# A change to a kernel

A Trainium2 kernel in raw Bass. Each change is traced through the code before it is run; then its result is given, and at the end why.

## The kernel

This version passes the check below. Parts that the changes do not touch are left out, as marked.

~~~python
from contextlib import ExitStack
import numpy as np
import concourse.bass as bass
from concourse import mybir
ALU = mybir.AluOpType
ACT = mybir.ActivationFunctionType
F32 = mybir.dt.float32
AX_X = mybir.AxisListType.X
P = 128
EPS = 1e-5
GROUP = 4
ONE = 1
TWO = 2
LAST_STAGE = 7
def wide(ap, axis, n):
    shape = list(ap.shape)
    shape[axis] = n
    return ap.broadcast_to(shape)
class Parts:
    pass
class Chain:
    def __init__(self, eng, sem, before=0, length=None):
        self.eng, self.sem, self.before, self.length, self.n = eng, sem, before, length, 0
    def __call__(self, ins):
        self.n += 1
        ins.then_inc(self.sem, 1)
        self.eng.wait_ge(self.sem, self.before + self.n)
    def close(self):
        assert self.length == self.n, (self.length, self.n)
def decoder(nc, d, out):
    B, T, D = d["x"].shape
    NG = B // GROUP
    GT = GROUP * T
    KD = D // P
    NKV = d["ctx_768"].shape[1]
    DC = d["ctx_768"].shape[2]
    KB = 125
    NJ = NKV // KB
    C1 = DC - P
    XH, XD = 16, D // 16
# ... lines 41 to 43 left out
    AH, AD = 8, 64
    E = 8
    SLOTS = 2 * P
    HALVES = (2 * B * T - E) // P + E
    PAIRED = HALVES // 2
    NT = PAIRED + E // 2
    ctx = ExitStack()
    with ctx:
# ... lines 52 to 54 left out
        def sem(name):
            stage_sems.append(nc.alloc_semaphore(name=name))
            return stage_sems[-1]
        counts = []
        def count(name, start=ONE):
            counts.append((sem(name), start))
# ... lines 61 to 71 left out
        psum = ctx.enter_context(nc.psum_tensor("banks", [P, 8, 512], F32))
        bank = [psum[:, i, :] for i in range(8)]
        x = sb("x_res", [T, B, D])
        mv = sb("x_mean_var", [T, B, 2])
        rstd = sb("x_rstd", [T, B])
        ident = sb("ident", [P, P])
        norm_tmp = sb("norm_tmp", [T, 3, B])
        stat6 = sb("stat6", [T, B, 6])
# ... lines 80 to 90 left out
        xa = []
# ... lines 92 to 100 left out
        xa[0].wo = sb("x0_wo", [P, KD, D])
        xa[0].bv = sb("x0_bv", [P, KD])
        xa[1].gb = sb("x1_gb", [P, 8])
        xa[1].b_wide = sb("x1_b_wide", [P, 4, P])
# ... lines 105 to 117 left out
        w.bq = first_stage("w_bq", [P, 4])
        w.bk = first_stage("w_bk", [P, 4])
        w.bv = first_stage("w_bv", [P, 4])
        w.bo = first_stage("w_bo", [T, D])
# ... lines 122 to 142 stand in the diff
            (w.ln_g[:], rows(d["L0_attn_ln_gamma"], T)),
            (w.ln_b[:], rows(d["L0_attn_ln_beta"], T)),
            (xa[0].wo[:], d["L0_xWo_T"].rearrange("(k p) n -> p k n", p=P)),
            (xa[0].bv[:], d["L0_xattn_bv"].rearrange("(k p) -> p k", p=P)),
            (xa[0].post[:], rows(d["L0_xattn_bo"], T)),
        ]
        later_loads = [
# ... lines 150 to 163 left out
            (w.ln_gb[:, 0:KD], cols(d["L1_attn_ln_g"], KD)),
            (w.ln_gb[:, KD:2 * KD], cols(d["L1_attn_ln_b"], KD)),
# ... lines 166 to 170 left out
            (xa[1].post[:], rows(d["L1_xattn_bv"], T)),
            (xa[1].gb[:, 0:KD], cols(d["L1_xattn_norm_g"], KD)),
            (xa[1].gb[:, KD:2 * KD], cols(d["L1_xattn_norm_b"], KD)),
            (xa[1].gb[:, 4:5], cols(d["L1_xattn_tnorm_g"][0:P], 1)),
            (xa[1].gb[0:C1, 5:6], d["L1_xattn_tnorm_g"][P:DC].rearrange("(p a) -> p a", a=1)),
            (xa[1].gb[:, 6:7], cols(d["L1_xattn_tnorm_b"][0:P], 1)),
            (xa[1].gb[0:C1, 7:8], d["L1_xattn_tnorm_b"][P:DC].rearrange("(p a) -> p a", a=1)),
# ... lines 178 to 208 stand in the diff
                made(pool.memset(ident[:], 0.0))
                made(pool.affine_select(out=ident[:], in_=ident[:], compare_op=ALU.not_equal, fill=1.0,
                                        base=0, pattern=[[-1, P]], channel_multiplier=1))
                for n in range(2):
# ... lines 213 to 237 stand in the diff
                pool.tensor_scalar(w.ln_b_wide[:, k, :], ident[:, 0:T], 0.0,
                                   w.ln_gb[:, KD + k:KD + k + 1], ALU.mult, ALU.add).then_inc(wide_ready, 1)
# ... lines 240 to 243 left out
        def fold_pe(pe, wide_ready, folded_ps):
            pe.wait_ge(later, later_n)
# ... lines 246 to 284 left out
        BY_HEAD = 2 * 2 * KD * 2
        def weight_by_head(act, i):
            n, k, h, query = i // 8, i // 4 % 2, i // 2 % 2, i % 2
            if i == 0:
                act.wait_ge(later, later_n)
                act.activation(xa[0].bq[:], xa[0].bq[:], ACT.Copy, scale=XD ** -0.5)
            src, dst = (xa[n].wq, xa[n].wqh) if query else (xa[n].wk, xa[n].wkh)
            parts = src[:, k, :].rearrange("c (p h d) -> c h d p", h=2, d=XD)
            act.activation(dst[:, k, h, :].rearrange("c (d p) -> c d p", d=XD), parts[:, h], ACT.Copy,
                           scale=XD ** -0.5 if query else 1.0)
# ... lines 295 to 303 left out
        def make_rstd_dve(dve, chain, std_ready, std_asked, stats, rs, tmp, double, six=None, width=D):
            if six is not None:
                mean_var(dve, chain, six, stats, tmp, width)
            chain(dve.tensor_scalar(tmp[:, 0, :], stats[:, :, 1], 1.0 + EPS if double else 1.0,
                                    EPS * EPS if double else EPS, ALU.mult, ALU.add))
            dve.sem_inc(std_asked, 1)
            dve.wait_ge(std_ready, 1)
            chain(dve.reciprocal(tmp[:, 2, :], tmp[:, 1, :]))
            chain(dve.tensor_tensor(tmp[:, 1, :], tmp[:, 2, :], tmp[:, 2, :], ALU.mult))
            chain(dve.tensor_tensor(tmp[:, 1, :], tmp[:, 1, :], tmp[:, 0, :], ALU.mult))
            chain(dve.tensor_scalar(tmp[:, 1, :], tmp[:, 1, :], -0.5, 1.5, ALU.mult, ALU.add))
            chain(dve.tensor_tensor(rs, tmp[:, 2, :], tmp[:, 1, :], ALU.mult))
        def make_rstd_act(act, std_ready, std_asked, tmp):
            act.wait_ge(std_asked, 1)
            act.activation(tmp[:, 1, :], tmp[:, 0, :], ACT.Sqrt).then_inc(std_ready, 1)
# ... lines 319 to 324 left out
        env = Parts()
        env.keep = keep
        env.nc, env.d, env.B, env.T, env.D, env.NG, env.GT, env.KD = (
            nc, d, B, T, D, NG, GT, KD)
        env.NKV, env.DC, env.KB, env.NJ, env.C1, env.XH, env.XD, env.AH = (
            NKV, DC, KB, NJ, C1, XH, XD, AH)
        env.AD, env.E, env.bank, env.x, env.mv, env.rstd, env.ident, env.norm_tmp = (
            AD, E, bank, x, mv, rstd, ident, norm_tmp)
        env.stat6, env.scratch, env.w, env.xa, env.sem, env.count, env.start_counts = (
            stat6, scratch, w, xa, sem, count, start_counts)
        env.psum, env.XU, env.SU, env.HALF = psum, XU, SU, HALF
        env.residual_stats, env.make_rstd_dve, env.make_rstd_act = (
            residual_stats, make_rstd_dve, make_rstd_act)
        env.k_halves = nc.dram_tensor("k_halves", [B, 2, 2, P, NKV + 1], F32, kind="Internal").ap()
        env.v_rows = nc.dram_tensor("v_rows", [B, P, NJ * XH * (XD + 1)], F32, kind="Internal").ap()
        env.q_halves = nc.dram_tensor("q_halves", [2, 2, 2, P, T], F32, kind="Internal").ap()
        env.x_rows = nc.dram_tensor("x_rows", [ONE + B * T, D], F32, kind="Internal").ap()
        env.y_rows = nc.dram_tensor("y_rows", [ONE + 2 * B * T + (NT + PAIRED) * P, D], F32, kind="Internal").ap()
        env.out = out
        env.cstat = cstat
        env.cmv, env.crstd, env.VH = cmv, crstd, XD + 1
# ... lines 346 to 351 stand in the diff
                  gated_attention, lambda e: cross_attention(e, 1), lambda e: experts(e, 1)]
        for stage in stages[:LAST_STAGE]:
            stage(env)
# ... lines 355 to 357 left out
def self_attention(e):
    nc, sem, bank, x, mv, rstd, ident, w = e.nc, e.sem, e.bank, e.x, e.mv, e.rstd, e.ident, e.w
    T, D, B, NG, GT, KD, H, HD = e.T, e.D, e.B, e.NG, e.GT, e.KD, e.AH, e.AD
    UNITS = GROUP * 2
    HU = H // 2
    SCORE = (0, 6)
    TURNED, PV = bank[2], bank[3]
    psum, PAIR = e.psum, 2
    JOB = (bank[4], bank[5])
# ... lines 367 to 369 left out
    OWN = {0: ("v", 2), 1: ("v", 3)}
    NEXT = {0: (("xT", 0),), 1: (("xT", 1),),
# ... lines 372 to 377 stand in the diff
            return st.enter_context(nc.sbuf_tensor(name, shape, F32))
        y_all, y_stat = e.keep.y, e.keep.y_stat
        xn = sb("sa_xn", [T, GROUP, D])
        xnT = sb("sa_xnT", [P, 2, KD, GT])
        qT = sb("sa_qT", [P, 2, 4, GT])
        kT = sb("sa_kT", [P, 2, 4, GT])
# ... lines 384 to 388 left out
        oT = sb("sa_oT", [P, 2, 4, T])
        crows = sb("sa_ctx_rows", [e.KB, CROWS, e.NJ, e.DC])
# ... lines 391 to 396 stand in the diff
        q_ps, k_ps = count("sa_q_ps"), count("sa_k_ps")
        q_ready, k_ready = count("sa_q_ready"), count("sa_k_ready")
# ... lines 399 to 409 left out
        c_loaded, c_read = [flag(f"sa_ctx_loaded{r}") for r in range(CROWS)], count("sa_ctx_read")
# ... lines 411 to 415 left out
        def unit(n):
            return divmod(n, UNITS)
        e.start_counts()
# ... lines 419 to 425 stand in the diff
                        sp.dma_start(crows[at, b % CROWS], rows_of[at]).then_inc(c_loaded[b % CROWS], 16)
            @block.tensor
            def _(pe):
                def job(g, j, n):
                    r = g % 2
                    to = JOB[n % 2]
# ... lines 432 to 438 left out
                    if j in ("q", "k"):
                        wt, done, ready, to = (w.q, q_ps, q_ready, JOB[0]) if j == "q" else \
# ... lines 441 to 443 left out
                        else:
                            pe.wait_ge(ready, ONE + g * 4 + n)
# ... lines 446 to 451 left out
                    if j == "v":
                        if n == 0:
                            pe.wait_ge(q_ready, ONE + g * 4 + 4)
                        elif n == 1:
                            pe.wait_ge(k_ready, ONE + g * 4 + 4)
# ... lines 457 to 464 left out
                def scores(g, u):
                    r = g % 2
                    s, part = divmod(u, 2)
                    if u == 0:
                        pe.wait_ge(q_ready, ONE + g * 4 + 4)
                        pe.wait_ge(k_ready, ONE + g * 4 + 4)
                    pe.wait_ge(shifted, ONE + least(g * UNITS + u - 1))
# ... lines 472 to 480 left out
                def turn_prob(g, u):
                    pe.wait_ge(weighed, ONE + g * UNITS + u + 1)
                    pe.wait_ge(pT_ready, ONE + g * UNITS + u)
# ... lines 484 to 486 left out
                def values(g, u):
                    r = g % 2
                    s, part = divmod(u, 2)
                    if part == 0:
                        pe.wait_ge(v_dve if s % 2 else v_act, ONE + g * 2 + s // 2 + 1)
                    pe.wait_ge(pT_ready, ONE + g * UNITS + u + 1)
                    pe.wait_ge(oT_ready, ONE + g * UNITS + u)
                    for i in range(PAIR):
                        for odd in range(2):
                            last = pe.matmul(PV[odd * HD:(odd + 1) * HD, i * T:(i + 1) * T],
                                             v[:, r, s, 2 * (PAIR * part + i) + odd, :],
                                             probT[:, u % 2, odd * PAIR + i, :], start=True, stop=True)
                    last.then_inc(pv_ps, 1)
                def project(g, s):
                    to = JOB[Y[s]]
                    if s == 3:
                        pe.wait_ge(v_dve, ONE + least(min(g + 1, NG - 1) * 2 + 1))
                    elif g + 1 < NG:
                        pe.wait_ge(k_ready if s == 2 else q_ready, ONE + (g + 1) * 4 + (1, 3, 4)[s])
                    pe.wait_ge(oT_ready, ONE + g * UNITS + 2 * s + 2)
                    pe.wait_ge(y_done, ONE + g * GROUP + s)
                    for k in range(4):
# ... lines 509 to 518 stand in the diff
                    turn_prob(g, u)
                    if n + 2 < NG * UNITS:
                        scores(*unit(n + 2))
# ... lines 522 to 525 left out
                        job(*j)
                    if u % 2 == 0 and n > 0:
                        project(*divmod(n // 2 - 1, GROUP))
# ... lines 529 to 535 stand in the diff
                        act.wait_ge(xT_ps, ONE + g * KD + n + 1)
                        act.wait_ge(v_ps, ONE + least((g - 1) * GROUP))
                        act.activation(xnT[:, r, n, :], JOB[n][:, 0:GT], ACT.Copy).then_inc(xT_ready, 1)
                    if j == "q":
                        act.wait_ge(q_ps, ONE + g * 4 + n + 1)
# ... lines 541 to 546 stand in the diff
                        act.activation(v[:, r, n, :, 0:HD], JOB[0][0:T, :].rearrange("t (h e) -> t h e", e=HD),
                                       ACT.Copy).then_inc(v_act, 1)
                def exp(g, u):
                    act.wait_ge(shifted, ONE + g * UNITS + u + 1)
                    act.activation(prob[:, u % 2], prob[:, u % 2], ACT.Exp, scale=HD ** -0.5).then_inc(exp_done, 1)
                def copy_probT(g, u):
                    act.wait_ge(pT_ps, ONE + g * UNITS + u + 1)
                    act.wait_ge(pv_ps, ONE + least(g * UNITS + u - 1))
                    act.activation(probT[:, u % 2].rearrange("t a b -> t (a b)"), TURNED[0:T, 0:HU * T],
                                   ACT.Copy).then_inc(pT_ready, 1)
                def copy_oT(g, u):
                    s, part = divmod(u, 2)
                    act.wait_ge(pv_ps, ONE + g * UNITS + u + 1)
                    act.wait_ge(y_ps, ONE + least(g * GROUP + s - 1))
# ... lines 561 to 566 stand in the diff
                for n in range(NG * UNITS):
                    g, u = unit(n)
                    if n > 0:
                        copy_oT(*unit(n - 1))
                    copy_probT(g, u)
                    if n + 2 < NG * UNITS:
# ... lines 573 to 585 stand in the diff
                    dve.tensor_scalar(xn[:, s, :], x[:, b, :], mv[:, b, 0:1], rstd[:, b:b + 1],
# ... lines 587 to 593 stand in the diff
                                          ALU.add).then_inc(k_ready, 1)
                    if j == "v" and n % 2 == 1:
                        dve.wait_ge(v_ps, ONE + g * GROUP + n + 1)
                        dve.wait_ge(pv_ps, ONE + least(g * UNITS - UNITS))
                        dve.tensor_copy(v[:, r, n, :, 0:HD], JOB[1][0:T, :].rearrange("t (h e) -> t h e", e=HD))\
                           .then_inc(v_dve, 1)
                def shift(g, u):
                    dve.wait_ge(s_ps, ONE + g * UNITS + u + 1)
# ... lines 602 to 605 left out
                    dve.wait_ge(mx_done, ONE + g * UNITS + u + 1)
                    dve.wait_ge(pT_ps, ONE + least(g * UNITS + u - 1))
                    dve.tensor_tensor(prob[:, u % 2].rearrange("t (o i) k -> t o i k", o=2), sc,
                                      wide(m4.unsqueeze(3), 3, T), ALU.subtract).then_inc(shifted, 1)
                def weigh(g, u):
                    dve.wait_ge(exp_done, ONE + g * UNITS + u + 1)
                    dve.tensor_reduce(total[:, u % 2, 0, :], prob[:, u % 2], AX_X, ALU.add).then_inc(summed, 1)
                    dve.wait_ge(summed, ONE + (g * UNITS + u) * 2 + 1)
                    dve.reciprocal(total[:, u % 2, 1, :], total[:, u % 2, 0, :]).then_inc(summed, 1)
                    dve.wait_ge(summed, ONE + (g * UNITS + u) * 2 + 2)
                    dve.tensor_tensor(prob[:, u % 2], prob[:, u % 2], wide(total[:, u % 2, 1, :].unsqueeze(2), 2, T),
                                      ALU.mult).then_inc(weighed, 1)
                def keep_y(g, s):
                    b = g * GROUP + s
                    dve.wait_ge(y_ps, ONE + b + 1)
                    dve.tensor_tensor(y_all[:, b, :], JOB[Y[s]][0:T, 0:D], w.bo[:], ALU.add).then_inc(y_done, 1)
                    dve.wait_ge(y_done, ONE + b + 1)
                    dve.memset(e.scratch[0:T, s % GROUP:s % GROUP + 1], 0.0)
                    dve.bn_stats(y_stat[:, b, :], y_all[:, b, :])
                def context_stats(g, s):
                    dve.wait_ge(c_loaded[s % CROWS], (g * (GROUP // CROWS) + s // CROWS) * 32 + 32)
                    dve.memset(e.scratch[:, s:s + 1], 0.0)
                    for j in range(e.NJ):
                        last = dve.bn_stats(e.cstat[:, (g * GROUP + s) * e.NJ + j, :], crows[:, s % CROWS, j, :])
# ... lines 630 to 641 stand in the diff
                    if u % 2 == 1 and n > 1:
                        keep_y(*divmod(n // 2 - 1, GROUP))
                    if n + 1 < NG * UNITS:
                        weigh(*unit(n + 1))
                    if n + 2 < NG * UNITS:
# ... lines 647 to 654 left out
def context_writer(e, layer, first, n, tag, sb):
    nc, sem, bank, ident, d = e.nc, e.sem, e.bank, e.ident, e.d
    H, HD, KB, NJ, NKV, DC, C1, VH = e.XH, e.XD, e.KB, e.NJ, e.NKV, e.DC, e.C1, e.VH
    D = e.D
# ... lines 659 to 662 left out
    TURNED = 4 if layer == 0 else 2
# ... lines 664 to 671 left out
    preset = sem(tag + "preset")
    ctx_loaded = [sem(f"{tag}ctx_loaded{r}") for r in range(LOADS)]
    k_stored, v_stored = [sem(tag + "k_even"), sem(tag + "k_odd")], [sem(tag + "v_even"), sem(tag + "v_odd")]
    cn_ready, cT_ps, cT_ready = e.count(tag + "cn_ready"), e.count(tag + "cT_ps"), e.count(tag + "cT_ready")
    k_ps, k_high, k_low = e.count(tag + "k_ps"), e.count(tag + "k_high"), e.count(tag + "k_low")
# ... lines 677 to 730 left out
    def project(pe, i):
# ... lines 732 to 735 left out
        for m in range(2):
# ... lines 737 to 740 left out
            last.then_inc(k_ps, 1)
        for js, to, done, ready in ((range(2), V01[i % 2], v01_ps, v01_ready),
                                    (range(2, NJ), V2[i % 2], v2_ps, v2_ready)):
            pe.wait_ge(ready, ONE + least(i - 1))
# ... lines 745 to 761 left out
    def copy_cT(act, i):
        for k in range(2):
            act.wait_ge(cT_ps, ONE + 2 * i + k + 1)
            act.wait_ge(v2_ps, ONE + least(i - 1))
            act.activation(ctxT[:, i % TURNED, k, :], TURN[k][:, 0:NKV], ACT.Copy).then_inc(cT_ready, 1)
    def scalar(act, i):
# ... lines 768 to 774 left out
        for m in range(2):
            act.wait_ge(k_ps, ONE + 2 * i + m + 1)
            if i >= 2:
                act.wait_ge(k_stored[i % 2], 16 * (i // 2))
            act.activation(halves[:, i % 2, m, 0, 0:NKV], KEYS[m][:, 0:NKV], ACT.Identity,
                           bias=a.bk[:, m:m + 1]).then_inc(k_high, 1)
# ... lines 781 to 823 left out
def project_context(e):
    nc, sem, bank = e.nc, e.sem, e.bank
    B = e.B
    with ExitStack() as st:
# ... lines 828 to 831 left out
        fold_chain, c_chain, c_asked, c_std = sem("p0_fold"), sem("p0_c_chain"), sem("p0_c_asked"), sem("p0_c_std")
        wide_ready, folded_ps = sem("p0_wide_ready"), sem("p0_folded_ps")
        y_asked, y_std, y_chain = sem("p0_y_asked"), sem("p0_y_std"), sem("p0_y_chain")
        factors_ready, moved, rested = sem("p0_factors_ready"), sem("p0_moved"), sem("p0_rested")
        y_all, y_mv, y_rstd, y_tmp, y_stat, coef = (
            e.keep.y, e.keep.y_mv, e.keep.y_rstd, e.keep.y_tmp, e.keep.y_stat, e.keep.coef)
        x, mv, rstd, w, NG = e.x, e.mv, e.rstd, e.w, e.NG
# ... lines 839 to 841 left out
        with nc.Block() as block:
            @block.sync
            def _(sp):
                c.sync(sp)
                c.stored(sp)
            @block.gpsimd
            def _(pool):
                e.fold_wide(pool, wide_ready)
            @block.tensor
            def _(pe):
                for i in range(B):
                    c.tensor(pe, i)
                    if i == FOLD:
                        e.fold_pe(pe, wide_ready, folded_ps)
            @block.scalar
            def _(act):
                def move(b):
                    act.activation(y_all[:, b, :], y_all[:, b, :], ACT.Identity, bias=coef[:, 2, b:b + 1],
                                   scale=y_rstd[:, b:b + 1]).then_inc(moved, 1)
                    act.activation(x[:, b, :], x[:, b, :], ACT.Identity, bias=coef[:, 1, b:b + 1],
                                   scale=coef[:, 0, b:b + 1]).then_inc(moved, 1)
                for i in range(B):
                    c.scalar(act, i)
                    if i == 0:
                        e.make_rstd_act(act, y_std, y_asked, y_tmp)
                    if i == MOVE:
                        act.wait_ge(factors_ready, 1)
                    if MOVE <= i < MOVE + B // 2:
                        move(2 * (i - MOVE))
                        move(2 * (i - MOVE) + 1)
                    if i == ASK:
                        e.make_rstd_act(act, c_std, c_asked, ctmp)
            @block.vector
            def _(dve):
                def factors():
                    chain = Chain(dve, y_chain)
# ... lines 878 to 896 left out
                for i in range(B):
# ... lines 898 to 903 left out
                    if i == ASK:
                        chain = Chain(dve, c_chain)
# ... lines 906 to 908 left out
def cross_attention(e, layer):
    nc, sem, psum, bank, x, mv, rstd, ident, d = e.nc, e.sem, e.psum, e.bank, e.x, e.mv, e.rstd, e.ident, e.d
    T, D, B, NG, KD, H, HD = e.T, e.D, e.B, e.NG, e.KD, e.XH, e.XD
    KB, NJ, NKV = e.KB, e.NJ, e.NKV
# ... lines 913 to 916 left out
    PV, JOB = bank[6], bank[7]
# ... lines 918 to 928 left out
    with ExitStack() as st:
# ... lines 930 to 933 left out
        def flag(name):
            return sem(n_ + name)
# ... lines 936 to 951 left out
        std_asked, std_ready, pre = flag("std_asked"), flag("std_ready"), flag("pre")
# ... lines 953 to 971 left out
        with nc.Block() as block:
# ... lines 973 to 1151 left out
            def _(act):
# ... lines 1153 to 1170 left out
                def copy_o4(g, u):
# ... lines 1172 to 1174 left out
                    act.activation(o4T[:, s % 2, q, :], PV[:, 0:T], ACT.Copy).then_inc(o4_ready, 1)
# ... lines 1176 to 1203 left out
            def _(pool):
                def make_diag(g, u):
                    pool.wait_ge(max_done, ONE + g * (2 * NU) + 2 * (u + 1))
                    pool.wait_ge(st_ps, ONE + since(g, NU * NJ, NJ * (u - RING + 1)))
                    pool.tensor_tensor(diag[:, u % RING], wide(ident[0:T, 0:T].unsqueeze(1), 1, HU),
                                      wide(mx[:, u % RING, :].unsqueeze(2), 2, T), ALU.mult).then_inc(diag_ready, 1)
                def add_post(g, s):
                    b = g * GROUP + s
                    pool.wait_ge(xn_ready, ONE + b + 1)
                    pool.tensor_tensor(x[:, b, :], x[:, b, :], a.post[:], ALU.add).then_inc(x_post, 1)
# ... lines 1214 to 1226 left out
            def _(dve):
                dve.memset(v[:, :, VROW:], 0.0).then_inc(made, 1)
                chain = Chain(dve, pre)
# ... lines 1230 to 1303 left out
def experts(e, layer):
    nc, sem, bank, x, mv, rstd, ident, d = e.nc, e.sem, e.bank, e.x, e.mv, e.rstd, e.ident, e.d
    T, D, B, NG, GT, KD, E = e.T, e.D, e.B, e.NG, e.GT, e.KD, e.E
# ... lines 1307 to 1313 left out
    NT, PAIRED = e.NT, e.PAIRED
# ... lines 1315 to 1318 left out
    PARTS = 4
    with ExitStack() as st:
# ... lines 1321 to 1324 left out
        def flag(name):
            return sem(n_ + name)
# ... lines 1327 to 1330 left out
        gate_loads, std_asked, std_ready, pre = flag("gate_loads"), flag("std_asked"), flag("std_ready"), flag("pre")
# ... lines 1332 to 1336 left out
        listed, x_loaded = flag("listed"), [flag("x_even"), flag("x_odd")]
# ... lines 1338 to 1360 left out
        with ExitStack() as inner:
# ... lines 1362 to 1388 left out
            per = 2 * B // PARTS
# ... lines 1390 to 1395 left out
            with nc.Block() as block:
                @block.sync
                def _(sp):
                    gate = d["L0_ffn_gate_w"] if layer == 0 else d["router_T"]
                    with nc.allow_non_contiguous_dma(reason="eight columns of the gate"):
                        sp.dma_start(gw[:], gate.rearrange("(k p) n -> p k n", p=P)).then_inc(gate_loads, 16)
                    if with_bias:
                        sp.dma_start(gb[:], d["L0_ffn_gate_b"].partition_broadcast(T)).then_inc(gate_loads, 16)
                    sp.wait_ge(const_made, 7)
                    sp.dma_start(e.x_rows[0:ONE], zero[:]).then_inc(rows_out, 16)
                    for g in range(NG):
                        sp.wait_ge(xn_ready, ONE + g * GROUP + GROUP)
                        sp.dma_start(e.x_rows[ONE + g * GT:ONE + (g + 1) * GT].rearrange("(s t) c -> t s c", t=T),
                                     xn[:, g * GROUP:(g + 1) * GROUP, :]).then_inc(rows_out, 16)
                    sp.wait_ge(owned, 1)
                    load_weights(sp, 0, 0)
                    sp.wait_ge(rows_out, 16 * (NG + 1))
                @block.gpsimd
                def _(pool):
                    made = Chain(pool, const_made)
                    made(pool.iota(iota_i[:], pattern=[[1, NI]], base=0, channel_multiplier=0))
                    made(pool.memset(ones[:], 1.0))
                    made(pool.memset(before[:], 1.0))
                    made(pool.affine_select(out=before[:], in_=before[:], compare_op=ALU.is_gt, fill=0.0,
                                            base=0, pattern=[[1, T]], channel_multiplier=-1))
                    made(pool.iota(row_i[:], pattern=[[B * T, 2], [T, B]], base=ONE, channel_multiplier=1))
                    made(pool.iota(spare_i[:], pattern=[[P, NQ]], base=ONE + 2 * B * T, channel_multiplier=1))
                    made(pool.memset(zero[:], 0.0))
                    pool.wait_ge(listed, 1)
                    pool.wait_ge(rows_out, 16 * (NG + 1))
                    for n in range(2):
                        for j in range(NS):
                            gather(pool, n, j)
                @block.tensor
                def _(pe):
# ... lines 1431 to 1461 left out
                    for n in range(2 * B):
                        part, m = divmod(n, per)
# ... lines 1464 to 1470 left out
                def _(act):
                    e.make_rstd_act(act, std_ready, std_asked, e.norm_tmp)
                    for g in range(NG):
                        for k in range(KD):
                            act.wait_ge(xT_ps, ONE + g * KD + k + 1)
                            if g >= 2:
                                act.wait_ge(logit_ps, ONE + g - 1)
                            act.activation(xTg[:, g % 2, k, :], bank[g % 2 * KD + k][:, 0:GT], ACT.Copy)\
                               .then_inc(xT_ready, 1)
                    act.wait_ge(exp_asked, 1)
                    act.activation(top[:, 2, :], top[:, 2, :], ACT.Exp).then_inc(exp_done, 1)
                @block.vector
                def _(dve):
                    chain = Chain(dve, pre)
# ... lines 1485 to 1638 left out
        with nc.Block() as block:
# ... lines 1640 to 1665 left out
            def _(sp):
                def weights(n, i, r):
                    sp.wait_ge(y_ready, TWO + n - 1)
                    load_weights(sp, n, r)
                def tile(n, i, r):
                    if after(n, i, r):
                        weights(*after(n, i, r))
                all_tiles(sp, tile)
# ... lines 1674 to 1707 left out
            def _(act):
# ... lines 1709 to 1714 left out
                def tile(n, i, r):
                    width = halves(n) * P
                    for f in range(NF):
                        act.wait_ge(up_ps, ONE + n * NF + f + 1)
                        act.wait_ge(down_ps, ONE + n)
                        if layer == 0:
                            act.activation(hT[:, f, 0:width], bank[1 + f % 3][:, 0:width], ACT.Gelu,
                                           bias=b1[:, r, f:f + 1]).then_inc(h_raw, 1)
# ... lines 1723 to 1729 left out
            def _(dve):
                def tile(n, i, r):
                    width = halves(n) * P
                    if layer == 1:
                        for f in range(NF):
                            dve.wait_ge(h_raw, ONE + n * NF + f + 1)
                            dve.tensor_tensor(hT[:, f, 0:width], hT[:, f, 0:width], hT[:, f, 0:width], ALU.mult)\
                               .then_inc(h_ready, 1)
                    dve.wait_ge(down_ps, ONE + n + 1)
                    dve.wait_ge(y_free, TWO + n - 1)
                    for j in range(halves(n)):
                        ps = bank[4 + 2 * r + j][:, 0:D]
                        if layer == 0:
                            last = dve.tensor_tensor(y[:, r, j, :], ps, b2[:, r, :], ALU.add)
                        else:
                            last = dve.tensor_copy(y[:, r, j, :], ps)
                    last.then_inc(y_ready, 1)
                all_tiles(dve, tile)
# ... lines 1748 to 1755 left out
        with nc.Block() as block:
            if layer == 0:
                @block.sync
                def _(sp):
                    late.sync(sp)
                    late.stored(sp)
                @block.tensor
                def _(pe):
                    for m in range(B):
                        late.tensor(pe, m)
                @block.scalar
                def _(act):
                    for m in range(B):
                        late.scalar(act, m)
            else:
                @block.sync
                def _(sp):
                    for g in range(NG):
                        sp.wait_ge(added, 2 * GROUP * (g + 1))
                        sp.dma_start(e.out[g * GROUP:(g + 1) * GROUP].rearrange("b t d -> t b d"),
                                     x[:, g * GROUP:(g + 1) * GROUP, :]).then_inc(out_stored, 16)
                    sp.wait_ge(out_stored, 16 * NG)
            @block.gpsimd
            def _(pool):
                if layer == 0:
                    late.first_loaded(pool)
                for g in range(NG):
                    if g >= RING:
                        pool.wait_ge(added, 2 * GROUP * (g - RING + 1))
                    for c in range(2):
                        first = ONE + c * (B * T) + g * GT
                        pool.dma_start(near[:, g % RING, c], e.y_rows[first:first + GT].rearrange(
                            "(s t) d -> t s d", t=T)).then_inc(collected[g % RING], 16)
            @block.vector
            def _(dve):
                link = Chain(dve, added)
                if layer == 0:
                    late.presets(dve)
                for b in range(B):
                    if layer == 0:
                        late.vector(dve, b)
                    g, s = divmod(b, GROUP)
                    dve.wait_ge(collected[g % RING], 32 * (g // RING + 1))
                    for c in range(2):
                        link(dve.scalar_tensor_tensor(out=x[:, b, :], in0=near[:, g % RING, c, s, :],
                                                      scalar=share[:, c, b:b + 1], in1=x[:, b, :], op0=ALU.mult,
                                                      op1=ALU.add))
                    if layer == 0:
                        e.residual_stats(dve, b)
def gated_attention(e):
    nc, sem, bank, x, mv, rstd, ident, w = e.nc, e.sem, e.bank, e.x, e.mv, e.rstd, e.ident, e.w
    T, D, B, NG, GT, KD = e.T, e.D, e.B, e.NG, e.GT, e.KD
    EE = 512
    NE = EE // P
    with ExitStack() as st:
# ... lines 1811 to 1814 left out
        def flag(name):
            return sem("ga_" + name)
# ... lines 1817 to 1822 left out
        qT, kT = sb("qT", [P, GT]), sb("kT", [P, GT])
# ... lines 1824 to 1826 left out
        asked1, std1, asked2, std2, pre = flag("asked1"), flag("std1"), flag("asked2"), flag("std2"), flag("pre")
# ... lines 1828 to 1838 left out
        with nc.Block() as block:
# ... lines 1840 to 1927 left out
            def _(act):
# ... lines 1929 to 1943 left out
                def silu_u(g, s):
                    act.wait_ge(u_ps, ONE + g * NE + s + 1)
                    act.wait_ge(h_ready, ONE + g * NE)
                    act.activation(uT[:, s, :], bank[6 + s % 2][:, 0:GT], ACT.Silu,
                                   bias=w.b_in_u[:, s:s + 1]).then_inc(u_ready, 1)
# ... lines 1949 to 1972 left out
            def _(pool):
                for g in range(NG):
                    pool.wait_ge(xn1_ready, ONE + g * GROUP + GROUP)
                    pool.tensor_tensor(xn1[:], xn1[:], wide(w.b_out[:].unsqueeze(1), 1, GROUP), ALU.add)\
                        .then_inc(xn1_based, 1)
# ... lines 1978 to 2069 left out
~~~

## The check

Each version is built for the chip and then run in the instruction-level simulator with its race detector on. The run must end, and the outputs must be finite and agree with the reference within bounds. A version can fail by a data race, a semaphore race, a deadlock, NaN or inf, wrong values, a read of memory that it has not written, or a refusal by the build. The simulator fills memory that was never written with NaN and refuses most reads of bytes that still belong to an earlier tile.

## Change 1, to the kernel above

~~~diff
--- before.py
+++ after.py
@@ -122,21 +122,23 @@
         w.ln_g = first_stage("w_ln_g", [T, D])
         w.ln_b = first_stage("w_ln_b", [T, D])
         XP = 4
-        x_loaded = [sem(f"x_loaded{i}") for i in range(XP)]
-        loads = sem("setup_loads")
+        x_loaded = [nc.alloc_semaphore(name=f"x_loaded{i}") for i in range(XP)]
+        qk_loaded = nc.alloc_semaphore(name="w_q_k_loaded")
+        wv_loaded = nc.alloc_semaphore(name="w_v_loaded")
+        loads = nc.alloc_semaphore(name="setup_loads")
         later = nc.alloc_semaphore(name="later_loads")
         const_ready = sem("const_ready")
-        fold_ps = sem("fold_ps")
         def cols(ap, k):
             return ap if k > 1 else ap.rearrange("(p k) -> p k", k=1)
         def rows(ap, parts):
             return ap.partition_broadcast(parts)
+        qk_loads = [
+            (w.q[:], d["L0_Wq"].rearrange("(k p) n -> p k n", p=P)),
+            (w.bq[:], cols(d["L0_bq"], 4)),
+            (w.k[:], d["L0_Wk"].rearrange("(k p) n -> p k n", p=P)),
+            (w.bk[:], cols(d["L0_bk"], 4)),
+        ]
         setup_loads = [
-            (w.q[:], d["L0_Wq"].rearrange("(k p) n -> p k n", p=P)),
-            (w.k[:], d["L0_Wk"].rearrange("(k p) n -> p k n", p=P)),
-            (w.bq[:], cols(d["L0_bq"], 4)),
-            (w.bk[:], cols(d["L0_bk"], 4)),
-            (w.v[:], d["L0_attn_W_v"].rearrange("(k p) n -> p k n", p=P)),
             (w.o[:], d["L0_attn_W_out"].rearrange("(k p) n -> p k n", p=P)),
             (w.bv[:], cols(d["L0_attn_b_v"], 4)),
             (w.bo[:], rows(d["L0_attn_b_out"], T)),
@@ -178,31 +180,40 @@
         ]
         head_biases = [(a, d[f"L{n}_xattn_b{q}"]) for n in range(2) for q, a in (("q", xa[n].bq), ("k", xa[n].bk))]
         turned_bias = nc.dram_tensor("biases_by_head", [len(head_biases), KD * P], F32, kind="Internal").ap()
-        bias_turned = sem("bias_turned")
+        bias_turned = nc.alloc_semaphore(name="bias_turned")
         later_n = 16 * (len(later_loads) + len(head_biases))
+        LATER = 3
         def residual_stats(dve, b, col=None):
             if col is not None:
                 dve.memset(scratch[0:T, col:col + 1], 0.0)
-            dve.bn_stats(stat6[:, b, :], x[:, b, :])
+            return dve.bn_stats(stat6[:, b, :], x[:, b, :])
+        def load_x(sp, i):
+            per = B // XP
+            sp.dma_start(x[:, i * per:(i + 1) * per, :],
+                         d["x"][i * per:(i + 1) * per].rearrange("b t d -> t b d")).then_inc(x_loaded[i], 16)
+        def load_setup(sp):
+            for dst, src in setup_loads:
+                sp.dma_start(dst, src, allow_slow_non_contiguous=True).then_inc(loads, 16)
+        def turn_biases(sp):
+            for i, (_, src) in enumerate(head_biases):
+                for h in range(2):
+                    sp.dma_start(turned_bias[i].rearrange("(d k p h) -> h d k p", d=XD, k=KD, h=2)[h],
+                                 src.rearrange("(p h d) k -> h d k p", h=2, d=XD)[h],
+                                 allow_slow_non_contiguous=True).then_inc(bias_turned, 16)
+        def load_turned(sp):
+            sp.wait_ge(bias_turned, 32 * len(head_biases))
+            for i, (dst, _) in enumerate(head_biases):
+                sp.dma_start(dst[:], turned_bias[i].rearrange("(q h) -> q h", h=2)).then_inc(later, 16)
+        def load_later(sp, part):
+            for dst, src in later_loads[part * LATER:(part + 1) * LATER]:
+                sp.dma_start(dst, src, allow_slow_non_contiguous=True).then_inc(later, 16)
         with nc.Block() as block:
             @block.sync
             def _(sp):
-                per = B // XP
-                for i in range(XP):
-                    sp.dma_start(x[:, i * per:(i + 1) * per, :],
-                                 d["x"][i * per:(i + 1) * per].rearrange("b t d -> t b d")).then_inc(x_loaded[i], 16)
-                for dst, src in setup_loads:
-                    sp.dma_start(dst, src, allow_slow_non_contiguous=True).then_inc(loads, 16)
-                for i, (_, src) in enumerate(head_biases):
-                    for h in range(2):
-                        sp.dma_start(turned_bias[i].rearrange("(d k p h) -> h d k p", d=XD, k=KD, h=2)[h],
-                                     src.rearrange("(p h d) k -> h d k p", h=2, d=XD)[h],
-                                     allow_slow_non_contiguous=True).then_inc(bias_turned, 16)
-                for dst, src in later_loads:
-                    sp.dma_start(dst, src, allow_slow_non_contiguous=True).then_inc(later, 16)
-                sp.wait_ge(bias_turned, 32 * len(head_biases))
-                for i, (dst, _) in enumerate(head_biases):
-                    sp.dma_start(dst[:], turned_bias[i].rearrange("(q h) -> q h", h=2)).then_inc(later, 16)
+                load_x(sp, 0)
+                for dst, src in qk_loads:
+                    sp.dma_start(dst, src, allow_slow_non_contiguous=True).then_inc(qk_loaded, 16)
+                sp.dma_start(w.v[:], d["L0_attn_W_v"].rearrange("(k p) n -> p k n", p=P)).then_inc(wv_loaded, 16)
             @block.gpsimd
             def _(pool):
                 made = Chain(pool, const_ready)
@@ -213,25 +224,19 @@
                     wt = xa[n]
                     made(pool.memset(wt.wk[C1:P, 1, :], 0.0))
                     made(pool.memset(wt.wv[C1:P, 1, :], 0.0))
-            @block.vector
-            def _(dve):
-                for b in range(B):
-                    if b % (B // XP) == 0:
-                        dve.wait_ge(x_loaded[b // (B // XP)], 16)
-                    residual_stats(dve, b)
-                dve.wait_ge(fold_ps, 1)
-                dve.tensor_tensor(w.bo[:], w.bo[:], bank[0][0:T, 0:D], ALU.add)
-                dve.tensor_tensor(xa[0].post[:], xa[0].post[:], bank[3][0:T, 0:D], ALU.add)
-            @block.tensor
-            def _(pe):
-                pe.wait_ge(loads, 16 * len(setup_loads))
-                for k in range(4):
-                    pe.matmul(bank[0][0:T, 0:D], wide(w.bv[:, k:k + 1], 1, T), w.o[:, k, :],
-                              start=(k == 0), stop=(k == 3))
-                for k in range(KD):
-                    last = pe.matmul(bank[3][0:T, 0:D], wide(xa[0].bv[:, k:k + 1], 1, T), xa[0].wo[:, k, :],
-                                     start=(k == 0), stop=(k == KD - 1))
-                last.then_inc(fold_ps, 1)
+        def attention_biases_pe(pe, banks, fold_ps):
+            pe.wait_ge(loads, 16 * len(setup_loads))
+            for k in range(4):
+                pe.matmul(banks[0][0:T, 0:D], wide(w.bv[:, k:k + 1], 1, T), w.o[:, k, :],
+                          start=(k == 0), stop=(k == 3))
+            for k in range(KD):
+                last = pe.matmul(banks[1][0:T, 0:D], wide(xa[0].bv[:, k:k + 1], 1, T), xa[0].wo[:, k, :],
+                                 start=(k == 0), stop=(k == KD - 1))
+            last.then_inc(fold_ps, 1)
+        def attention_biases_dve(dve, banks, fold_ps, folded):
+            dve.wait_ge(fold_ps, 1)
+            dve.tensor_tensor(w.bo[:], w.bo[:], banks[0][0:T, 0:D], ALU.add).then_inc(folded, 1)
+            dve.tensor_tensor(xa[0].post[:], xa[0].post[:], banks[1][0:T, 0:D], ALU.add).then_inc(folded, 1)
         def fold_wide(pool, wide_ready):
             pool.wait_ge(later, later_n)
             for k in range(KD):
@@ -346,6 +351,11 @@
         env.fold_wide, env.fold_pe, env.fold_dve, env.FOLDS = fold_wide, fold_pe, fold_dve, FOLDS
         env.weight_by_head, env.BY_HEAD = weight_by_head, BY_HEAD
         env.later, env.later_n = later, later_n
+        env.load_x, env.load_setup, env.load_later = load_x, load_setup, load_later
+        env.turn_biases, env.load_turned, env.XP = turn_biases, load_turned, XP
+        env.LATERS = -(-len(later_loads) // LATER)
+        env.x_loaded, env.qk_loaded, env.qk_n, env.wv_loaded = x_loaded, qk_loaded, 16 * len(qk_loads), wv_loaded
+        env.attention_biases_pe, env.attention_biases_dve = attention_biases_pe, attention_biases_dve
         env.SLOTS, env.NT, env.PAIRED = SLOTS, NT, PAIRED
         end_stage()
         stages = [self_attention, project_context, lambda e: cross_attention(e, 0), lambda e: experts(e, 0),
@@ -372,6 +382,8 @@
             2: (("q", 0), ("k", 0)), 3: (("q", 1), ("k", 1)), 4: (("q", 2), ("k", 2)), 5: (("q", 3), ("k", 3)),
             6: (("v", 0),), 7: (("v", 1),)}
     CROWS = 2
+    X0 = B // e.XP
+    BY_HEAD_AT = 5 * UNITS
     R16 = e.KB // 16 * 16
     with ExitStack() as st:
         def sb(name, shape):
@@ -391,6 +403,8 @@
         count, flag = e.count, sem
         std_asked, std_ready = flag("sa_std_asked"), flag("sa_std_ready")
         pre = flag("sa_pre")
+        rest_asked, rest_std, rest_pre = flag("sa_rest_asked"), flag("sa_rest_std"), flag("sa_rest_pre")
+        fold_ps, folded, x_stats = flag("sa_fold_ps"), flag("sa_folded"), flag("sa_x_stats")
         xn_ready = count("sa_xn_ready")
         xT_ps = count("sa_xT_ps")
         xT_ready = count("sa_xT_ready")
@@ -419,7 +433,17 @@
         with nc.Block() as block:
             @block.sync
             def _(sp):
+                for i in range(1, e.XP):
+                    e.load_x(sp, i)
+                    if i == 1:
+                        e.load_setup(sp)
                 for b in range(B):
+                    if CROWS <= b < CROWS + e.LATERS:
+                        e.load_later(sp, b - CROWS)
+                    if b == CROWS + e.LATERS:
+                        e.turn_biases(sp)
+                    if b == CROWS + e.LATERS + 2:
+                        e.load_turned(sp)
                     sp.wait_ge(c_read, ONE + least(b - CROWS + 1))
                     rows_of = e.d["ctx_768"][b].rearrange("(j p) c -> p j c", p=e.KB)
                     for at in (slice(0, R16), slice(R16, e.KB)):
@@ -509,10 +533,15 @@
                         last = pe.matmul(to[0:T, 0:D], oT[:, s % 2, k, :], w.o[:, k, :],
                                          start=(k == 0), stop=(k == 3))
                     last.then_inc(y_ps, 1)
+                pe.wait_ge(e.qk_loaded, e.qk_n)
                 for j in FIRST:
+                    if j == ("v", 0):
+                        pe.wait_ge(e.wv_loaded, 16)
                     job(0, *j)
                 scores(0, 0)
                 scores(0, 1)
+                e.attention_biases_pe(pe, (TURNED, PV), fold_ps)
+                pe.wait_ge(folded, 2)
                 for n in range(NG * UNITS):
                     g, u = unit(n)
                     jobs = jobs_of(g, u)
@@ -529,7 +558,8 @@
                 project(NG - 1, GROUP - 1)
             @block.scalar
             def _(act):
-                e.make_rstd_act(act, std_ready, std_asked, e.norm_tmp)
+                e.make_rstd_act(act, std_ready, std_asked, e.norm_tmp[:, :, 0:X0])
+                act.wait_ge(e.qk_loaded, e.qk_n)
                 def job(g, j, n):
                     r = g % 2
                     if j == "xT":
@@ -541,6 +571,10 @@
                         act.wait_ge(s_ps, ONE + least(g * UNITS - UNITS))
                         act.activation(qT[:, r, n, :], JOB[0][:, 0:GT], ACT.Identity,
                                        bias=w.bq[:, n:n + 1]).then_inc(q_ready, 1)
+                    if j == "k" and g == 0:
+                        act.wait_ge(k_ps, ONE + n + 1)
+                        act.activation(kT[:, 0, n, :], JOB[1][:, 0:GT], ACT.Identity,
+                                       bias=w.bk[:, n:n + 1]).then_inc(k_ready, 1)
                     if j == "v" and n % 2 == 0:
                         act.wait_ge(v_ps, ONE + g * GROUP + n + 1)
                         act.wait_ge(pv_ps, ONE + least(g * UNITS - UNITS))
@@ -561,6 +595,8 @@
                     act.activation(oT[:, s % 2, PAIR * part:PAIR * (part + 1), :].rearrange("p a b -> p (a b)"),
                                    PV[:, 0:PAIR * T], ACT.Copy).then_inc(oT_ready, 1)
                 for j in FIRST:
+                    if j == ("v", 0):
+                        e.make_rstd_act(act, rest_std, rest_asked, e.norm_tmp[:, :, X0:B])
                     job(0, *j)
                 exp(0, 0)
                 exp(0, 1)
@@ -573,13 +609,22 @@
                         exp(*unit(n + 2))
                     for j in jobs_of(g, u):
                         job(*j)
-                    if UNITS <= n < UNITS + e.BY_HEAD:
-                        e.weight_by_head(act, n - UNITS)
+                    if BY_HEAD_AT <= n < BY_HEAD_AT + e.BY_HEAD:
+                        e.weight_by_head(act, n - BY_HEAD_AT)
                 copy_oT(NG - 1, UNITS - 1)
             @block.vector
             def _(dve):
-                chain = Chain(dve, pre)
-                e.make_rstd_dve(dve, chain, std_ready, std_asked, mv, rstd[:], e.norm_tmp, False, e.stat6)
+                def stats(part):
+                    dve.wait_ge(e.x_loaded[part], 16)
+                    for b in range(part * X0, (part + 1) * X0):
+                        last = e.residual_stats(dve, b)
+                    last.then_inc(x_stats, 1)
+                def row_factors(chain, ready, asked, first, end):
+                    e.make_rstd_dve(dve, chain, ready, asked, mv[:, first:end], rstd[:, first:end],
+                                    e.norm_tmp[:, :, first:end], False, e.stat6[:, first:end])
+                stats(0)
+                dve.wait_ge(x_stats, 1)
+                row_factors(Chain(dve, pre), std_ready, std_asked, 0, X0)
                 def norm(g, s):
                     dve.wait_ge(xT_ps, ONE + g * KD)
                     b = g * GROUP + s
@@ -587,7 +632,7 @@
                                       ALU.subtract, ALU.mult).then_inc(xn_ready, 1)
                 def job(g, j, n):
                     r = g % 2
-                    if j == "k":
+                    if j == "k" and g > 0:
                         dve.wait_ge(k_ps, ONE + g * 4 + n + 1)
                         dve.wait_ge(s_ps, ONE + least(g * UNITS - UNITS))
                         dve.tensor_scalar(kT[:, r, n, :], JOB[1][:, 0:GT], w.bk[:, n:n + 1], None,
@@ -630,12 +675,17 @@
                     last.then_inc(c_read, 1)
                 for s in range(GROUP):
                     norm(0, s)
+                for part in range(1, e.XP):
+                    stats(part)
+                dve.wait_ge(x_stats, e.XP)
+                row_factors(Chain(dve, rest_pre), rest_std, rest_asked, X0, B)
                 for j in FIRST:
                     job(0, *j)
                 for s in range(GROUP):
                     norm(1, s)
                 shift(0, 0)
                 shift(0, 1)
+                e.attention_biases_dve(dve, (TURNED, PV), fold_ps, folded)
                 weigh(0, 0)
                 for n in range(NG * UNITS):
                     g, u = unit(n)
~~~

### Trace

1. The hunks, in order.
 - Setup semaphores: `x_loaded0..3`, `setup_loads` and `bias_turned` move from `sem(...)` to `nc.alloc_semaphore`; `w_q_k_loaded` and `w_v_loaded` are new; the setup `fold_ps` goes. Four loads move to `qk_loads`, and `w.v` gets its own.
 - Setup block: sync issues only `load_x(sp, 0)`, the q/k loads and `w.v`. Helpers wrap the rest. `residual_stats` returns its instruction.
 - The vector and tensor setup blocks become `attention_biases_dve` and `attention_biases_pe`, with banks passed in.
 - env gains names, `LATERS` among them.
 - self_attention: `X0`, `BY_HEAD_AT = 5 * UNITS`, six new flags.
 - Sync: the x parts 1..3 and the setup loads are issued ahead of its loop, the other remaining loads are threaded through it.
 - PE: waits on `qk_loaded` and `wv_loaded`, bias folding into banks 2 and 3, a wait on `folded`.
 - Act: two Sqrt handshakes, group 0's k jobs, a later `weight_by_head`.
 - DVE: row statistics in two portions, k jobs only for g > 0, bias adds after `shift(0, 1)`.

2. Setup block. Do transfers that outlive the block lose their semaphore at `end_stage()`? The list that `sem` fills is `stage_sems`; every transfer that can now cross the boundary counts on a semaphore allocated outside that list. `const_ready` stays in it, and each increment of it is waited on by the `made` chain. Closed.

3. x and its statistics. `stats(0)` waits `x_loaded[0] >= 16`, one DMA of 16. It runs b = 0..X0-1, and its last `bn_stats` increments `x_stats` to 1; DVE waits 1. The Trainium skill makes VectorE's queue strict FIFO but says a same-engine read after write needs a semaphore; `dve.wait_ge(x_stats, 1)` supplies it before `mean_var` reads `stat6`. Parts 1..3 raise the count to 2, 3, 4, and `e.XP` = 4 is awaited. Each part has its own x semaphore, so no transfer can fill in for another.

4. Row factors. Slices `[:, first:end]` of `mv`, `rstd`, `stat6` and the last axis of `norm_tmp` keep the ranks that `make_rstd_dve` indexes. Could columns 0..X0-1 still be missing when `norm(0, s)` runs? It touches b = 0..3, so X0 >= 4 is needed, hence B >= 16; B itself is not printed. The chain waits after its last product before the norm. `norm(1, s)` follows the second `row_factors`, so b = 4..7 and later are ready too. The two portions use separate semaphores for chain, asked and ready.

5. The second Sqrt handshake. DVE stops at `rest_std`; can Act reach it? Act runs `make_rstd_act(act, rest_std, rest_asked, ...)` just before `("v", 0)`. FIRST is left out; OWN gives v 2 and 3 and NEXT gives v 0 and 1 to the following group, so the first group's v 0 and 1 belong in FIRST. Before that point Act needs xT, q and possibly k from PE. PE needs `xn_ready` from `norm(0, s)`, already issued, and evacuations by Act alone, because k for g = 0 is now Act's. Had DVE kept those k jobs, they would lie behind `rest_std`; the printed `if j == "k" and g > 0` removes that. DVE in turn needs x parts 1..3, which sync issues with no wait ahead. No cycle.

6. `k_ready` now has two incrementing engines. Act takes it from ONE to ONE + 4 with `act.wait_ge(k_ps, ONE + n + 1)`. Can DVE's group 1 increment meet a wait meant for group 0? DVE needs `k_ps >= ONE + 5`, from a PE job in the main loop. PE passed `scores(0, 0)` first, which waits `k_ready >= ONE + 4`. All of Act's increments precede DVE's. The same path orders the writes of `kT`, whose slots 0 and 1 differ anyway; group 2 returns to slot 0 after `s_ps`.

7. Act's k operand: bank 5 source, `bias=w.bk[:, n:n + 1]` a per-partition column, SBUF result, Identity, the same form as the q job. Act waits `qk_loaded >= 64`, four transfers of 16. DVE reads `w.bk` for g > 0 without that wait; its `k_ps` wait descends from PE, which waits `e.qk_n` first. Closed.

8. `w.v` is awaited by PE before v 0; all later v jobs are on PE after it. `w.o` and the biases: `pe.wait_ge(loads, 16 * len(setup_loads))` counts exactly the shortened list, and `load_setup` issues that whole list. PE reads `w.o` in `project` only after that wait.

9. Bias folding in banks 2 and 3. These are TURNED and PV. Is either in use? PE has issued only FIRST (banks 4, 5) and two scores (`SCORE = (0, 6)`). It writes both groups with `start` on each first matmul, increments `fold_ps`, then waits `folded >= 2` before any `turn_prob` or `values`. DVE reads bank 2, then bank 3, each add incrementing `folded`. PE's completions are in order, so the increment on the last matmul covers both groups, and no bank has two engines at once.

10. Does DVE reach these adds? It passes v 1, `norm(1, s)` needing `xT_ps >= ONE + 2`, and two shifts needing scores issued before the folding. None depends on `folded`. Act's two `exp` calls only need `shifted`. Closed.

11. `w.bo` is written by DVE and later read in `keep_y` by the same engine with no direct wait. `keep_y` waits `y_ps >= ONE + b + 1`, and PE increments that only after `folded >= 2`. Ordered. DMA into `w.bo` and `xa[0].post` precedes the adds through `loads`, then `fold_ps`. `post` is next used in a later stage.

12. Sync's later transfers. Slices of 3 at b = 2..2 + LATERS - 1 cover the whole list, since LATERS rounds up. At most about 30 entries fit in the printed line numbers, so LATERS is near 10: `turn_biases` at b = 12, `load_turned` at b = 14 after `bias_turned >= 128` (8 transfers of 16). With B >= 16 those are reached, and `later` totals `later_n`. Waiting for the full sum makes the shared semaphore sound.

13. Can Act's wait on `later` at n = 40 block sync? Sync at b = 14 has passed `c_read >= ONE + 12`. DVE's placement of `context_stats` is left out; at four contexts per eight units, twelve are finished near n = 24. Act at n = 40 implies DVE has weighed nearly as far. No cycle at that rate.

14. `BY_HEAD_AT` = 40, and BY_HEAD = 8 * KD, where `i // 8` and `i // 4 % 2` imply KD = 2, so 16 calls, n = 40..55. They all run only if NG * 8 >= 56, so B >= 28. Is B that large? The input shape is not printed. `fold_wide`, `fold_pe` and stage one would use unprepared `wqh`/`wkh` if it were 16. `B // XP` and `B // GROUP` only require a multiple of four; B = 32 suits the printed schedule. This remains an assumption.

15. Other readers of later-loaded data: `fold_wide` and `fold_pe` wait `later_n`; the other stages follow the stage boundary after Act's wait. No new SBUF tensor appears. About fourteen more semaphores are alive in self_attention, eight of them lasting; the total cannot be formed.

16. Forecast. Every moved load has a counted wait ahead of its first reader, directly, through PE, or through Act's wait and the stage boundary. The riskiest access is the folding in banks 2 and 3, closed by `pe.wait_ge(folded, 2)`. What remains is the unprinted B for `BY_HEAD_AT` and the hidden FIRST and context placement. A pass is expected.

Verdict before the run: it passes the check (chance of passing: 80 in 100).

### Result

The version passed the check. It also gave the right result on a Trainium2 chip.

## Why change 1 passed

A near version failed with a data race:

~~~text
RaceCondition: Single-core race (core 0)
READ(stat6) without proper synchronization with prior op WRITE(stat6) which is DVE instruction #1, but this READ is only synchronized with DVE instructions through #0.
Prior Instruction I-2810 : DVE BNStats wait:S[x_loaded0]>=16 out=[dt.float32@stat6_set:[[192, 112], [1, 6]]] in=[dt.float32@x_res_set:[[8192, 112], [1, 256]]] 
Current Instruction I-2818 : DVE TensorTensor out=[dt.float32@norm_tmp_set:[[96, 112], [1, 8]]] in=[dt.float32@stat6_set+1:[[192, 112], [6, 8]], dt.float32@stat6_set+4:[[192, 112], [6, 8]]] op=AluOpType.add  update:S[sa_pre]++1
~~~

From that version to this one:

~~~diff
--- before.py
+++ after.py
@@ -187,5 +187,5 @@
             if col is not None:
                 dve.memset(scratch[0:T, col:col + 1], 0.0)
-            dve.bn_stats(stat6[:, b, :], x[:, b, :])
+            return dve.bn_stats(stat6[:, b, :], x[:, b, :])
         def load_x(sp, i):
             per = B // XP
@@ -405,5 +405,5 @@
         pre = flag("sa_pre")
         rest_asked, rest_std, rest_pre = flag("sa_rest_asked"), flag("sa_rest_std"), flag("sa_rest_pre")
-        fold_ps, folded = flag("sa_fold_ps"), flag("sa_folded")
+        fold_ps, folded, x_stats = flag("sa_fold_ps"), flag("sa_folded"), flag("sa_x_stats")
         xn_ready = count("sa_xn_ready")
         xT_ps = count("sa_xT_ps")
@@ -618,9 +618,11 @@
                     dve.wait_ge(e.x_loaded[part], 16)
                     for b in range(part * X0, (part + 1) * X0):
-                        e.residual_stats(dve, b)
+                        last = e.residual_stats(dve, b)
+                    last.then_inc(x_stats, 1)
                 def row_factors(chain, ready, asked, first, end):
                     e.make_rstd_dve(dve, chain, ready, asked, mv[:, first:end], rstd[:, first:end],
                                     e.norm_tmp[:, :, first:end], False, e.stat6[:, first:end])
                 stats(0)
+                dve.wait_ge(x_stats, 1)
                 row_factors(Chain(dve, pre), std_ready, std_asked, 0, X0)
                 def norm(g, s):
@@ -676,4 +678,5 @@
                 for part in range(1, e.XP):
                     stats(part)
+                dve.wait_ge(x_stats, e.XP)
                 row_factors(Chain(dve, rest_pre), rest_std, rest_asked, X0, B)
                 for j in FIRST:
~~~

Moving the row statistics into `self_attention` puts the `bn_stats` writes of `stat6` and their reader, `mean_var` inside `row_factors`, on one engine in one block. In the kernel before the change the writes stood in the setup block, and the end of that block together with `end_stage()` likely ordered them. Here `last.then_inc(x_stats, 1)` with `dve.wait_ge(x_stats, 1)`, and later `dve.wait_ge(x_stats, e.XP)`, take over.

The near version lacks those lines. Its message names I-2810, the `BNStats` of b = 0, and I-2818, a `TensorTensor` add that reads `stat6` for eight values of b. The write is DVE instruction #1, and the read is synchronized only through #0. A count of 8 in the read is X0. The rule comes from the message and from the Trainium skill on VectorE: program order on that engine does not make a read after a write safe without a semaphore. The second wait guards the rows of parts 1 to 3 in the same way; the message stops at the first pair.

The k evacuation moved to ScalarE for group 0, and the folding in banks 2 and 3, bounded by `pe.wait_ge(folded, 2)`, are the other tight places. Both hold.

The trace in hindsight. The forecast was right. Step 3 decided it: it quotes the exact wait that the near version lacks and gives the same-engine rule. Step 16 ranks the folding above `x_stats`, while the run shows the statistics to be a place that does break.

The message's strides settle the open shapes: 192 / 6 gives B = 32 and 8192 / 32 gives D = 256. So KD = 2, X0 = 8, NG * 8 = 64, and n = 40..55 runs in full, which clears the doubts of steps 4, 12 and 14. Steps 5 and 13 rested on the left-out FIRST and context placement. In step 14, the claim that `fold_wide` uses `wqh` has no printed support.

To carry over. When a VectorE write and its VectorE reader are moved into the same block, check for a semaphore increment on the last writer and a wait before the first reader, for each portion of the split loop.
